# A change to a kernel

A Trainium2 kernel in raw Bass for eight cores. Each change is traced through the code before it is run; then its result is given, and at the end why.

## The inputs

From the reference program:

~~~python
kernel_name = 'mk_conv_preact_d2_conv_nhwc192_fe9032'
_drawn_inputs = setup_inputs
def setup_inputs(seed: int = 0):
    np.random.seed(seed)
    _w = jnp.asarray
    def _rec_inputs():
        import jax
        import jax.numpy as jnp
        _gk = jax.random.key(seed)
        x = -0.0003482 + 1 * jax.random.normal(jax.random.fold_in(_gk, 1), (4, 128, 192, 192), jnp.float32)
        return x
    x = _rec_inputs()
    def _L0_conv_setup():
        import jax, jax.numpy as jnp
        import numpy as np
        K_SIZE = 7
        key = jax.random.key(seed)
        k0, k1, k2, k3 = jax.random.split(key, 4)
        B, C, H, W = (4, 128, 192, 192)
        O, K = (128, K_SIZE)
        x = jax.random.normal(k0, (B, C, H, W), dtype=jnp.float32)
        offsets = jax.random.normal(k1, (B, K, H, W), dtype=jnp.float32) * 0.5
        tumor_center = jax.random.uniform(k2, (B, 2), dtype=jnp.float32) * H
        kernel_w = jax.random.normal(k3, (O * K, C), dtype=jnp.float32) / np.sqrt(C)
        kernel_b = jnp.zeros((O * K,), dtype=jnp.float32)
        return {'x': x, 'offsets': offsets, 'tumor_center': tumor_center, 'kernel_w': kernel_w, 'kernel_b': kernel_b}
    _L0_conv_all = _L0_conv_setup()
    _L0_conv_in = {k: v for k, v in _L0_conv_all.items() if k in ('offsets', 'tumor_center', 'kernel_w', 'kernel_b', )}
    del _L0_conv_all
    def _L1_conv_setup():
        import jax, jax.numpy as jnp
        import numpy as np
        K_SIZE = 7
        key = jax.random.key(seed)
        k0, k1, k2, k3 = jax.random.split(key, 4)
        B, C, H, W = (4, 128, 192, 192)
        O, K = (128, K_SIZE)
        x = jax.random.normal(k0, (B, C, H, W), dtype=jnp.float32)
        offsets = jax.random.normal(k1, (B, K, H, W), dtype=jnp.float32) * 0.5
        tumor_center = jax.random.uniform(k2, (B, 2), dtype=jnp.float32) * H
        kernel_w = jax.random.normal(k3, (O * K, C), dtype=jnp.float32) / np.sqrt(C)
        kernel_b = jnp.zeros((O * K,), dtype=jnp.float32)
        return {'x': x, 'offsets': offsets, 'tumor_center': tumor_center, 'kernel_w': kernel_w, 'kernel_b': kernel_b}
    _L1_conv_all = _L1_conv_setup()
    _L1_conv_in = {k: v for k, v in _L1_conv_all.items() if k in ('offsets', 'tumor_center', 'kernel_w', 'kernel_b', )}
    del _L1_conv_all
    return {
        "x": x,
        "L0_conv_offsets": _L0_conv_in["offsets"],
        "L0_conv_tumor_center": _L0_conv_in["tumor_center"],
        "L0_conv_kernel_w": _L0_conv_in["kernel_w"],
        "L0_conv_kernel_b": _L0_conv_in["kernel_b"],
        "L1_conv_offsets": _L1_conv_in["offsets"],
        "L1_conv_tumor_center": _L1_conv_in["tumor_center"],
        "L1_conv_kernel_w": _L1_conv_in["kernel_w"],
        "L1_conv_kernel_b": _L1_conv_in["kernel_b"],
    }
def setup_inputs(seed=0):
    import zlib
    import numpy as np
    out = dict(_drawn_inputs(seed))
    spreads = {'L0_conv_kernel_b': (0.0, 0.1), 'L1_conv_kernel_b': (0.0, 0.1)}
    factors = {}
    for name, (base, spread) in spreads.items():
        noise = np.random.default_rng([zlib.crc32(name.encode()), seed]).standard_normal(out[name].shape)
        drawn = base * np.exp(spread * noise) if base else spread * noise
        out[name] = jnp.asarray(drawn.astype(out[name].dtype))
    for name, factor in factors.items():
        out[name] = (out[name] * factor).astype(out[name].dtype)
    return out
~~~

## The kernel

This version passes the check below.

~~~python
from contextlib import ExitStack
import concourse.bass as bass
from concourse import mybir
F32 = mybir.dt.float32
F32R = mybir.dt.float32r
BF16 = mybir.dt.bfloat16
ALU = mybir.AluOpType
ACT = mybir.ActivationFunctionType
AX = mybir.AxisListType
CORES = 8
C = 128
TAPS = 7
ALL_GROUPS = 32
EPS = 1e-5
LAYERS = 2
ORDER = '00000011001100110011100110011111'
BATCHES = (((0,), ()), ((1,), ()), ((2, 3), ()), ((4, 5), (0, 1)), ((6, 7), (2, 3)), ((8, 9), (4, 5)), ((10, 11), (6, 7)), ((12, 13), (8, 9)), ((14, 15), (10, 11)), ((), (12, 13)), ((), (14, 15)))
HI0_SLOTS = (-1, -1, -1, 0, 0, 1, 4, 5, 8, 9, 13, 13, 15, 17, 18, 19)
SQUARE0_SLOTS = (-1, -1, 0, 0, 1, 1, 3, 4, 6, 6, 10, 12, 14, 17, 18, 20)
SQUARE1_SLOTS = (2, 2, 3, 5, 7, 9, 11, 12, 14, 16, 21, 21, 25, 25, 27, 28)
HI1_ON_ACT = (15,)
HI1_AHEAD = 2
HI_RING = (6, 4)
LO_RING = 4
S_RING = 2
SPREAD = (0.6, 0.95)
W1_AFTER = 3
EARLY = 2
WARM_UP = (6, 0, 2)
W1_SLOT = 1
SUM1_SLOT = 0
S_BANKS = 3
Z_BANKS = 2
UNITS = 2
STEPS = ("variance", "guarded variance", "inverse", "bias of s", "mean W 1", "correction", "std", "beta")
WINDOW = 7
GAPS = 4
class Plan:
    def __init__(self, groups):
        self.jobs = [(int(layer), ORDER[:p].count(layer)) for p, layer in enumerate(ORDER)]
        assert sorted(self.jobs) == [(layer, g) for layer in range(LAYERS) for g in range(groups)]
        self.slot = {job: p for p, job in enumerate(self.jobs)}
        self.chain_of, self.column, self.chains, columns = {}, {}, [], 0
        for n, batch in enumerate(BATCHES):
            batch_jobs = [(layer, g) for layer in range(LAYERS) for g in batch[layer]]
            for job in batch_jobs:
                self.chain_of[job], self.column[job] = n, columns
                columns += 1
            first = min(self.slot[job] for job in batch_jobs)
            fed = max(max(HI0_SLOTS[g], SQUARE0_SLOTS[g]) if layer == 0 else SQUARE1_SLOTS[g]
                      for layer, g in batch_jobs)
            fed = max(fed, first - 1 - WINDOW)
            if n > 1:
                fed = max(fed, self.chains[-1][2][-1] // GAPS)
            start, gaps = GAPS * (fed + 1), GAPS * (first - fed - 1)
            assert n == 0 or fed < first - 1, (n, fed, first)
            share = SPREAD[gaps > GAPS] * gaps / len(STEPS)
            self.chains.append((fed, first, [start + int(share * i) for i in range(len(STEPS))]))
        self.columns = columns
        self.act = {p: [] for p in range(-1, len(self.jobs))}
        for p, work in self.act.items():
            work += [("hi", 1, g) for g in HI1_ON_ACT if self.slot[1, g] == p + HI1_AHEAD]
            work += [("hi", 0, g) for g in range(groups) if HI0_SLOTS[g] == p]
            work += [("square", 0, g) for g in range(groups) if g > 0 and SQUARE0_SLOTS[g] == p]
            work += [("square", 1, g) for g in range(groups) if SQUARE1_SLOTS[g] == p]
        self.mean_squares = {p: [n for n, chain in enumerate(self.chains) if n > 0 and chain[0] + 1 == p]
                             for p in range(len(self.jobs))}
        self.roots = {(p, i): [] for p in range(len(self.jobs)) for i in range(2)}
        for n, (_, first, gaps) in enumerate(self.chains):
            if n > 0:
                p = gaps[STEPS.index("guarded variance")] // GAPS
                self.roots[(p + 1, 0) if p + 1 < first else (p, 1)].append(n)
    def count(self, kind, layer, g):
        done = 0
        for p in sorted(self.act):
            for k, l, i in self.act[p]:
                done += k == kind
                if (k, l, i) == (kind, layer, g):
                    return done
        raise KeyError((kind, layer, g))
def build(nc, x, w0, b0, w1, b1, out):
    GROUPS, _, N = x.shape
    COUNT = C * N
    S_COLS = N // S_BANKS
    UNIT = N // UNITS
    Z_COLS = UNIT // Z_BANKS
    plan = Plan(GROUPS)
    jobs, slot, chains = plan.jobs, plan.slot, plan.chains
    assert UNITS == 2 and max(S_COLS, Z_COLS) <= 512 and S_COLS * S_BANKS == Z_COLS * Z_BANKS * UNITS == N
    ctx = ExitStack()
    with ctx:
        def sb(name, shape, dt=F32):
            return ctx.enter_context(nc.sbuf_tensor(name, shape, dt))
        def sem(name):
            return ctx.enter_context(nc.semaphore(name))
        x_sb = sb("x_sb", [C, GROUPS, N])
        x_hi = [sb(f"x_hi{l}", [C, HI_RING[l], N], F32R) for l in range(LAYERS)]
        x_lo = sb("x_lo", [C, LO_RING, N], F32R)
        s_sb = sb("s_sb", [C, S_RING, N])
        act_junk = sb("act_junk", [C, 2, N], BF16)
        dve_junk = sb("dve_junk", [C, N], BF16)
        x_sums = sb("x_sums", [C, 2, GROUPS])
        y_sum = sb("y_sum", [C, UNITS, GROUPS])
        x1_squares = sb("x1_squares", [C, GROUPS])
        squared_mean = sb("squared_mean", [C, plan.columns])
        mean_w = sb("mean_w", [C, plan.columns])
        var = sb("var", [C, plan.columns])
        squared_root = sb("squared_root", [C, plan.columns])
        root = sb("root", [C, plan.columns])
        inv_var = sb("inv_var", [C, plan.columns])
        s_bias = sb("s_bias", [C, plan.columns])
        beta = sb("beta", [C, plan.columns])
        w_in = sb("w_in", [C, LAYERS, TAPS * C])
        b_in = sb("b_in", [C, LAYERS, TAPS])
        w_sum = sb("w_sum", [C, LAYERS, C])
        w_row = sb("w_row", [C, LAYERS])
        b_sum = sb("b_sum", [C, LAYERS])
        wt1 = sb("wt1", [C, C])
        wt_hi = sb("wt_hi", [C, LAYERS, C], F32R)
        wt_lo = sb("wt_lo", [C, LAYERS, C], F32R)
        ones = sb("ones", [C, 512], F32R)
        averaging = sb("averaging", [C, C])
        ident = sb("ident", [C, C])
        s_ps = ctx.enter_context(nc.psum_tensor("s_ps", [C, S_BANKS, 512], F32))
        z_ps = ctx.enter_context(nc.psum_tensor("z_ps", [C, UNITS, Z_BANKS, 512], F32))
        stat_ps = ctx.enter_context(nc.psum_tensor("stat_ps", [C, 512], F32))
        turned = (z_ps[:, 0, 0, 0:C], s_ps[:, S_BANKS - 1, S_COLS:S_COLS + C])
        correction = sb("correction", [C, plan.columns])
        std = sb("std", [C, plan.columns])
        raw_var = sb("raw_var", [C, plan.columns])
        x_loaded = [sem(f"x_loaded{g}") for g in range(GROUPS)]
        w_loaded = [sem(f"w_loaded{l}") for l in range(LAYERS)]
        stored = sem("stored")
        ident_ready = sem("ident_ready")
        consts_ready = sem("consts_ready")
        w_summed = [sem(f"w_summed{l}") for l in range(LAYERS)]
        w_turned = sem("w_turned")
        w_hi_ready = sem("w_hi_ready")
        w_ready = sem("w_ready")
        hi_ready = sem("hi_ready")
        hi1_ready = sem("hi1_ready")
        first_lo_ready = sem("first_lo_ready")
        lo_ready = sem("lo_ready")
        squared = sem("squared")
        first_squared = sem("first_squared")
        sums_ready = sem("sums_ready")
        s_ready = sem("s_ready")
        prod_ready = sem("prod_ready")
        y_ready = sem("y_ready")
        added = sem("added")
        stat_ready = sem("stat_ready")
        step_done = sem("step_done")
        mean_squared = sem("mean_squared")
        root_ready = sem("root_ready")
        def wait(e, s, value):
            if value > 0:
                e.wait_ge(s, value)
        def wait_step(e, n, name):
            e.wait_ge(step_done, len(STEPS) * n + STEPS.index(name) + 1)
        def span(n, layer=None):
            first = sum(len(groups) for batch in BATCHES[:n] for groups in batch)
            k0, k1 = (len(groups) for groups in BATCHES[n])
            at, end = {None: (0, k0 + k1), 0: (0, k0), 1: (k0, k0 + k1)}[layer]
            return slice(first + at, first + end), slice(at, end)
        def hi_of(layer, g):
            return x_hi[layer][:, g % HI_RING[layer]]
        def wait_hi(e, layer, g):
            if layer == 1 and g not in HI1_ON_ACT:
                e.wait_ge(hi1_ready, g + 1 - sum(i < g for i in HI1_ON_ACT))
            else:
                e.wait_ge(hi_ready, plan.count("hi", layer, g))
        def wait_hi_free(e, layer, g):
            if g >= HI_RING[layer]:
                e.wait_ge(prod_ready, UNITS * (slot[layer, g - HI_RING[layer]] + 1))
        def unit_of(tile, a):
            return tile[:, UNIT * a:UNIT * (a + 1)].rearrange("p (k n) -> p k n", k=Z_BANKS)
        block = ctx.enter_context(nc.Block())
        @block.sync
        def _(sp):
            for g in range(GROUPS):
                sp.dma_start(x_sb[:, g], x[g]).then_inc(x_loaded[g], 16)
                if g == W1_AFTER:
                    sp.dma_start(w_in[:, 1], w1.rearrange("(o k) c -> o (k c)", k=TAPS)).then_inc(w_loaded[1], 16)
                    sp.dma_start(b_in[:, 1], b1.rearrange("(o k) -> o k", k=TAPS)).then_inc(w_loaded[1], 16)
            for g in range(GROUPS - 1):
                sp.wait_ge(added, UNITS * (slot[1, g] + 1))
                sp.dma_start(out[g], x_sb[:, g]).then_inc(stored, 16)
            last = GROUPS - 1
            for a in range(UNITS):
                part = slice(UNIT * a, UNIT * (a + 1))
                sp.wait_ge(added, UNITS * slot[1, last] + a + 1)
                sp.dma_start(out[last][:, part], x_sb[:, last, part]).then_inc(stored, 16)
            sp.wait_ge(stored, 16 * (GROUPS + UNITS - 1))
        @block.scalar
        def _(act):
            def weights_hi(l):
                nc.scalar.activation(wt_hi[:, l], turned[l], ACT.Copy).then_inc(w_hi_ready, 1)
            def split_hi(layer, g):
                wait_hi_free(act, layer, g)
                if layer == 0:
                    act.wait_ge(x_loaded[g], 16)
                    nc.scalar.activation(hi_of(0, g), x_sb[:, g], ACT.Copy,
                                         accum_out=x_sums[:, 0, g:g + 1]).then_inc(hi_ready, 1)
                else:
                    act.wait_ge(added, UNITS * (slot[0, g] + 1))
                    nc.scalar.activation(hi_of(1, g), x_sb[:, g], ACT.Copy).then_inc(hi_ready, 1)
            def square(layer, g):
                n = plan.count("square", layer, g)
                if layer == 0:
                    act.wait_ge(x_loaded[g], 16)
                else:
                    act.wait_ge(added, UNITS * (slot[0, g] + 1))
                wait(act, squared, n - 2)
                to = x_sums[:, 1, g:g + 1] if layer == 0 else x1_squares[:, g:g + 1]
                nc.scalar.activation(act_junk[:, n % 2], x_sb[:, g], ACT.Square,
                                     accum_out=to).then_inc(squared, 1)
            def square_mean(n):
                of, at = span(n)
                act.wait_ge(stat_ready, n + 1)
                nc.scalar.activation(squared_mean[:, of], stat_ps[:, at], ACT.Square).then_inc(mean_squared, 1)
            def take_root(n):
                of, _ = span(n)
                wait_step(act, n, "guarded variance")
                nc.scalar.activation(root[:, of], var[:, of], ACT.Sqrt).then_inc(root_ready, 1)
                act.wait_ge(root_ready, 2 * n + 1)
                nc.scalar.activation(squared_root[:, of], root[:, of], ACT.Square).then_inc(root_ready, 1)
            def scale_sums(p):
                layer, g = jobs[p]
                column = plan.column[layer, g]
                wait_step(act, plan.chain_of[layer, g], "bias of s")
                act.wait_ge(sums_ready, p + 1)
                wait(act, y_ready, UNITS * (p + 1 - S_RING))
                nc.scalar.activation(s_sb[:, p % S_RING].rearrange("p (k n) -> p k n", k=S_BANKS),
                                     s_ps[:, :, 0:S_COLS], ACT.Identity, scale=inv_var[:, column:column + 1],
                                     bias=s_bias[:, column:column + 1]).then_inc(s_ready, 1)
            act.dma_start(w_in[:, 0], w0.rearrange("(o k) c -> o (k c)", k=TAPS)).then_inc(w_loaded[0], 16)
            act.dma_start(b_in[:, 0], b0.rearrange("(o k) -> o k", k=TAPS)).then_inc(w_loaded[0], 16)
            nc.scalar.preload_act_table(ACT.Sqrt)
            early = plan.act[-1]
            for kind, layer, g in early[:EARLY]:
                if kind == "hi":
                    split_hi(layer, g)
                else:
                    square(layer, g)
            act.wait_ge(w_turned, 1)
            weights_hi(0)
            for kind, layer, g in early[EARLY:]:
                if kind == "hi":
                    split_hi(layer, g)
                else:
                    square(layer, g)
            square_mean(0)
            take_root(0)
            for p in range(len(jobs)):
                if p == W1_SLOT:
                    act.wait_ge(sums_ready, p + 1)
                    nc.scalar.activation(wt1[:], turned[1], ACT.Copy).then_inc(w_hi_ready, 1)
                    weights_hi(1)
                scale_sums(p)
                for n in plan.mean_squares[p]:
                    square_mean(n)
                for n in plan.roots[p, 0]:
                    take_root(n)
                for kind, layer, g in plan.act[p]:
                    if kind == "hi":
                        split_hi(layer, g)
                    else:
                        square(layer, g)
                for n in plan.roots[p, 1]:
                    take_root(n)
        @block.gpsimd
        def _(pool):
            nc.gpsimd.memset(ident[:], 0.0).then_inc(ident_ready, 1)
            pool.wait_ge(ident_ready, 1)
            nc.gpsimd.affine_select(out=ident[:], in_=ident[:], compare_op=ALU.not_equal, fill=1.0, base=0,
                                    pattern=[[-1, C]], channel_multiplier=1).then_inc(ident_ready, 1)
            for p, (layer, g) in enumerate(jobs):
                ahead = p + 1
                if ahead < len(jobs) and jobs[ahead][0] == 1 and jobs[ahead][1] not in HI1_ON_ACT:
                    nxt = jobs[ahead][1]
                    pool.wait_ge(added, UNITS * (slot[0, nxt] + 1))
                    wait_hi_free(pool, 1, nxt)
                    nc.gpsimd.tensor_scalar(hi_of(1, nxt), x_sb[:, nxt], 1.0, 0.0, ALU.mult,
                                            ALU.add).then_inc(hi1_ready, 1)
                if p == W1_SLOT + 1:
                    pool.wait_ge(w_hi_ready, LAYERS + 1)
                    nc.gpsimd.tensor_tensor(wt_lo[:, 1], wt1[:], wt_hi[:, 1].bitcast(F32),
                                            ALU.subtract).then_inc(w_ready, 1)
                if p == 0:
                    continue
                wait_hi(pool, layer, g)
                wait(pool, prod_ready, UNITS * (p + 1 - LO_RING))
                nc.gpsimd.tensor_tensor(x_lo[:, p % LO_RING], x_sb[:, g], hi_of(layer, g).bitcast(F32),
                                        ALU.subtract).then_inc(lo_ready, 1)
        @block.tensor
        def _(pe):
            def turn_weights(l):
                pe.wait_ge(w_summed[l], 1)
                nc.tensor.transpose(turned[l], w_sum[:, l], ident[:]).then_inc(w_turned, 1)
            def add_channels(n):
                wait(pe, step_done, len(STEPS) * n)
                k = sum(len(groups) for groups in BATCHES[n])
                (_, at0), (_, at1) = span(n, 0), span(n, 1)
                mean_and_sq = stat_ps[:, 0:2 * k].rearrange("p (j g) -> p j g", j=2)
                for layer, groups in enumerate(BATCHES[n]):
                    for g in groups:
                        if (layer, g) == (0, 0):
                            pe.wait_ge(first_squared, 1)
                        else:
                            pe.wait_ge(squared, plan.count("square", layer, g))
                    if groups and layer == 0:
                        of = slice(groups[0], groups[-1] + 1)
                        pe.wait_ge(hi_ready, plan.count("hi", 0, groups[-1]))
                        mm = nc.tensor.matmul(mean_and_sq[:, :, at0], averaging[:], x_sums[:, :, of], start=True,
                                              stop=True)
                    if groups and layer == 1:
                        of = slice(groups[0], groups[-1] + 1)
                        pe.wait_ge(y_ready, UNITS * (slot[0, groups[-1]] + 1))
                        sums = (x_sums[:, 0, of], y_sum[:, 0, of], y_sum[:, 1, of])
                        for i, part in enumerate(sums):
                            nc.tensor.matmul(mean_and_sq[:, 0, at1], averaging[:], part, start=i == 0,
                                             stop=i == len(sums) - 1)
                        mm = nc.tensor.matmul(mean_and_sq[:, 1, at1], averaging[:], x1_squares[:, of], start=True,
                                              stop=True)
                mm.then_inc(stat_ready, 1)
            def channel_sums(p):
                layer, g = jobs[p]
                if p == 0:
                    pe.wait_ge(first_lo_ready, 1)
                else:
                    pe.wait_ge(lo_ready, p)
                wait_hi(pe, layer, g)
                wait(pe, s_ready, p)
                if p == W1_SLOT:
                    turn_weights(1)
                for part, tile in enumerate((hi_of(layer, g), x_lo[:, p % LO_RING])):
                    for k in range(S_BANKS):
                        mm = nc.tensor.matmul(s_ps[:, k, 0:S_COLS], ones[:, 0:C], tile[:, S_COLS * k:S_COLS * (k + 1)],
                                              start=part == 0, stop=part == 1)
                mm.then_inc(sums_ready, 1)
            def products(p, a):
                layer, g = jobs[p]
                hi, lo = hi_of(layer, g), x_lo[:, p % LO_RING]
                pe.wait_ge(w_ready, layer + 1)
                wait(pe, added, UNITS * (p - 1) + a + 1)
                terms = ((wt_hi, hi), (wt_hi, lo), (wt_lo, hi))
                for n, (wt, tile) in enumerate(terms):
                    for k in range(Z_BANKS):
                        mm = nc.tensor.matmul(z_ps[:, a, k, 0:Z_COLS], wt[:, layer], unit_of(tile, a)[:, k],
                                              start=n == 0, stop=n == len(terms) - 1)
                mm.then_inc(prod_ready, 1)
            def warm_up(count):
                for _ in range(count):
                    nc.tensor.matmul(z_ps[:, 1, 1], ones[:, 0:C], ones[:], start=True, stop=True)
            pe.wait_ge(consts_ready, 2)
            warm_up(WARM_UP[0])
            pe.wait_ge(ident_ready, 2)
            turn_weights(0)
            warm_up(WARM_UP[1])
            add_channels(0)
            warm_up(WARM_UP[2])
            channel_sums(0)
            for n, chain in enumerate(chains):
                if n > 0 and chain[0] < 0:
                    add_channels(n)
            for p in range(len(jobs)):
                products(p, 0)
                if p + 1 < len(jobs):
                    channel_sums(p + 1)
                products(p, 1)
                for n, chain in enumerate(chains):
                    if n > 0 and chain[0] == p:
                        add_channels(n)
        @block.vector
        def _(dve):
            def sum_taps(l):
                dve.wait_ge(w_loaded[l], 32)
                nc.vector.tensor_reduce(w_sum[:, l], w_in[:, l].rearrange("p (k c) -> p c k", k=TAPS), AX.X,
                                        ALU.add).then_inc(w_summed[l], 1)
                nc.vector.tensor_reduce(b_sum[:, l:l + 1], b_in[:, l], AX.X, ALU.add).then_inc(w_summed[l], 1)
                dve.wait_ge(w_summed[l], 1)
                nc.vector.tensor_reduce(w_row[:, l:l + 1], w_sum[:, l], AX.X, ALU.add).then_inc(w_summed[l], 1)
            def weights_lo():
                dve.wait_ge(w_hi_ready, 1)
                nc.vector.tensor_tensor(wt_lo[:, 0], turned[0], wt_hi[:, 0].bitcast(F32),
                                        ALU.subtract).then_inc(w_ready, 1)
            def step(n, i):
                name = STEPS[i]
                of, at = span(n)
                k = at.stop
                mean_ps, mean_sq = stat_ps[:, 0:k], stat_ps[:, k:2 * k]
                if name == "variance":
                    dve.wait_ge(mean_squared, n + 1)
                    op = nc.vector.scalar_tensor_tensor(out=raw_var[:, of], in0=mean_sq, scalar=EPS,
                                                        in1=squared_mean[:, of], op0=ALU.add, op1=ALU.subtract)
                if name == "guarded variance":
                    wait_step(dve, n, "variance")
                    op = nc.vector.tensor_scalar(var[:, of], raw_var[:, of], EPS, None, ALU.max)
                if name == "inverse":
                    wait_step(dve, n, "guarded variance")
                    op = nc.vector.reciprocal(inv_var[:, of], var[:, of])
                if name == "bias of s":
                    wait_step(dve, n, "inverse")
                    op = nc.vector.scalar_tensor_tensor(out=s_bias[:, of], in0=inv_var[:, of], scalar=-float(C),
                                                        in1=mean_ps, op0=ALU.mult, op1=ALU.mult)
                if name == "mean W 1":
                    for l in range(LAYERS):
                        if BATCHES[n][l]:
                            to, part = span(n, l)
                            dve.wait_ge(w_summed[l], 3)
                            op = nc.vector.tensor_scalar(mean_w[:, to], stat_ps[:, part], w_row[:, l:l + 1], None, ALU.mult)
                if name == "correction":
                    dve.wait_ge(root_ready, 2 * (n + 1))
                    op = nc.vector.scalar_tensor_tensor(out=correction[:, of], in0=inv_var[:, of], scalar=-0.5,
                                                        in1=squared_root[:, of], op0=ALU.mult, op1=ALU.mult)
                if name == "std":
                    wait_step(dve, n, "correction")
                    op = nc.vector.scalar_tensor_tensor(out=std[:, of], in0=correction[:, of], scalar=1.5,
                                                        in1=root[:, of], op0=ALU.add, op1=ALU.mult)
                if name == "beta":
                    wait_step(dve, n, "std")
                    for l in range(LAYERS):
                        if BATCHES[n][l]:
                            to, part = span(n, l)
                            op = nc.vector.scalar_tensor_tensor(
                                out=beta[:, to], in0=std[:, to], scalar=b_sum[:, l:l + 1], in1=mean_w[:, to],
                                op0=ALU.mult, op1=ALU.subtract)
                op.then_inc(step_done, 1)
            def steps_due(gap):
                for n, (_, _, gaps) in enumerate(chains):
                    for i in range(len(STEPS)):
                        if n > 0 and gaps[i] == gap:
                            step(n, i)
            def multiply(p, a):
                layer, g = jobs[p]
                column = plan.column[layer, g]
                dve.wait_ge(s_ready, p + 1)
                dve.wait_ge(prod_ready, UNITS * p + a + 1)
                z = z_ps[:, a, :, 0:Z_COLS]
                nc.vector.scalar_tensor_tensor(out=z, in0=z, scalar=beta[:, column:column + 1],
                                               in1=unit_of(s_sb[:, p % S_RING], a), op0=ALU.add, op1=ALU.mult,
                                               accum_out=None if layer else y_sum[:, a, g:g + 1]).then_inc(y_ready, 1)
            def add(p, a):
                layer, g = jobs[p]
                dve.wait_ge(y_ready, UNITS * p + a + 1)
                z, xs = z_ps[:, a, :, 0:Z_COLS], unit_of(x_sb[:, g], a)
                nc.vector.tensor_tensor(xs, z, xs, ALU.add).then_inc(added, 1)
            nc.vector.memset(ones[:].bitcast(F32), 1.0).then_inc(consts_ready, 1)
            nc.vector.memset(averaging[:], 1.0 / COUNT).then_inc(consts_ready, 1)
            sum_taps(0)
            dve.wait_ge(x_loaded[0], 16)
            nc.vector.scalar_tensor_tensor(out=dve_junk[:], in0=x_sb[:, 0], scalar=1.0, in1=x_sb[:, 0],
                                           op0=ALU.mult, op1=ALU.mult,
                                           accum_out=x_sums[:, 1, 0:1]).then_inc(first_squared, 1)
            wait_hi(dve, *jobs[0])
            nc.vector.tensor_tensor(x_lo[:, 0], x_sb[:, 0], hi_of(0, 0).bitcast(F32),
                                    ALU.subtract).then_inc(first_lo_ready, 1)
            for i in range(len(STEPS)):
                if STEPS[i] == "correction":
                    weights_lo()
                step(0, i)
            for p, (layer, g) in enumerate(jobs):
                if p == SUM1_SLOT:
                    sum_taps(1)
                wait_step(dve, plan.chain_of[layer, g], "beta")
                for a in range(UNITS):
                    multiply(p, a)
                    steps_due(GAPS * p + 2 * a)
                    add(p, a)
                    steps_due(GAPS * p + 2 * a + 1)
def kernel(x, L0_conv_offsets, L0_conv_tumor_center, L0_conv_kernel_w, L0_conv_kernel_b,
           L1_conv_offsets, L1_conv_tumor_center, L1_conv_kernel_w, L1_conv_kernel_b):
    import numpy as np
    import concourse.bacc as bacc
    from concourse.bass_utils import run_bass_kernel_spmd
    x = np.asarray(x)
    B, _, H, W = x.shape
    per_image = CORES // B
    groups, gw = ALL_GROUPS // per_image, W // ALL_GROUPS
    shared = {"w0": L0_conv_kernel_w, "b0": L0_conv_kernel_b, "w1": L1_conv_kernel_w, "b1": L1_conv_kernel_b}
    shared = {n: np.ascontiguousarray(a) for n, a in shared.items()}
    cut = x.reshape(B, C, H, per_image, groups, gw).transpose(0, 3, 4, 1, 2, 5)
    cut = np.ascontiguousarray(cut).reshape(CORES, groups, C, H * gw)
    nc = bacc.Bacc("TRN2", target_bir_lowering=False, num_devices=1, dynamic_dma_scratch_size=4096)
    arrays = {"x": cut[0], **shared}
    aps = [nc.dram_tensor(n, a.shape, mybir.dt.from_np(a.dtype), kind="ExternalInput").ap() for n, a in arrays.items()]
    out = nc.dram_tensor("out", cut[0].shape, mybir.dt.from_np(x.dtype), kind="ExternalOutput").ap()
    build(nc, *aps, out)
    run = run_bass_kernel_spmd(nc, [{"x": cut[i], **shared} for i in range(CORES)], core_ids=list(range(CORES)))
    joined = np.stack([run.results[i]["out"] for i in range(CORES)])
    joined = joined.reshape(B, per_image, groups, C, H, gw).transpose(0, 3, 4, 1, 2, 5)
    return np.ascontiguousarray(joined).reshape(B, C, H, W)
~~~

## The check

Each version is built for the chip and then run in the instruction-level simulator with its race detector on. The run must end, and the outputs must be finite and agree with the reference within bounds. A version can fail by a data race, a semaphore race, a deadlock, NaN or inf, wrong values, a read of memory that it has not written, or a refusal by the build. The simulator fills memory that was never written with NaN and refuses most reads of bytes that still belong to an earlier tile.

## Change 1, to the kernel above

~~~diff
--- before.py
+++ after.py
@@ -32,7 +32,8 @@
 S_BANKS = 3
 Z_BANKS = 2
 UNITS = 2
-STEPS = ("variance", "guarded variance", "inverse", "bias of s", "mean W 1", "correction", "std", "beta")
+STEPS = ("variance", "guarded variance", "inverse", "bias of s", "mean W 1", "second inverse", "correction", "std",
+         "beta")
 WINDOW = 7
 GAPS = 4
 class Plan:
@@ -125,9 +126,8 @@
         z_ps = ctx.enter_context(nc.psum_tensor("z_ps", [C, UNITS, Z_BANKS, 512], F32))
         stat_ps = ctx.enter_context(nc.psum_tensor("stat_ps", [C, 512], F32))
         turned = (z_ps[:, 0, 0, 0:C], s_ps[:, S_BANKS - 1, S_COLS:S_COLS + C])
-        correction = sb("correction", [C, plan.columns])
-        std = sb("std", [C, plan.columns])
-        raw_var = sb("raw_var", [C, plan.columns])
+        names = ("var", "inverse", "correction", "std")
+        chain_ps = stat_ps[:, 64:64 + len(names) * 16].rearrange("p (i k) -> p i k", k=16)
         x_loaded = [sem(f"x_loaded{g}") for g in range(GROUPS)]
         w_loaded = [sem(f"w_loaded{l}") for l in range(LAYERS)]
         stored = sem("stored")
@@ -162,6 +162,8 @@
             k0, k1 = (len(groups) for groups in BATCHES[n])
             at, end = {None: (0, k0 + k1), 0: (0, k0), 1: (k0, k0 + k1)}[layer]
             return slice(first + at, first + end), slice(at, end)
+        def step_ps(name, at):
+            return chain_ps[:, names.index(name), at]
         def hi_of(layer, g):
             return x_hi[layer][:, g % HI_RING[layer]]
         def wait_hi(e, layer, g):
@@ -391,31 +393,34 @@
                 mean_ps, mean_sq = stat_ps[:, 0:k], stat_ps[:, k:2 * k]
                 if name == "variance":
                     dve.wait_ge(mean_squared, n + 1)
-                    op = nc.vector.scalar_tensor_tensor(out=raw_var[:, of], in0=mean_sq, scalar=EPS,
+                    op = nc.vector.scalar_tensor_tensor(out=step_ps("var", at), in0=mean_sq, scalar=EPS,
                                                         in1=squared_mean[:, of], op0=ALU.add, op1=ALU.subtract)
                 if name == "guarded variance":
                     wait_step(dve, n, "variance")
-                    op = nc.vector.tensor_scalar(var[:, of], raw_var[:, of], EPS, None, ALU.max)
+                    op = nc.vector.tensor_scalar(var[:, of], step_ps("var", at), EPS, None, ALU.max)
                 if name == "inverse":
                     wait_step(dve, n, "guarded variance")
                     op = nc.vector.reciprocal(inv_var[:, of], var[:, of])
                 if name == "bias of s":
                     wait_step(dve, n, "inverse")
-                    op = nc.vector.scalar_tensor_tensor(out=s_bias[:, of], in0=inv_var[:, of], scalar=-float(C),
-                                                        in1=mean_ps, op0=ALU.mult, op1=ALU.mult)
+                    op = nc.vector.scalar_tensor_tensor(out=s_bias[:, of], in0=mean_ps, scalar=-float(C),
+                                                        in1=inv_var[:, of], op0=ALU.mult, op1=ALU.mult)
                 if name == "mean W 1":
                     for l in range(LAYERS):
                         if BATCHES[n][l]:
                             to, part = span(n, l)
                             dve.wait_ge(w_summed[l], 3)
                             op = nc.vector.tensor_scalar(mean_w[:, to], stat_ps[:, part], w_row[:, l:l + 1], None, ALU.mult)
+                if name == "second inverse":
+                    op = nc.vector.reciprocal(step_ps("inverse", at), var[:, of])
                 if name == "correction":
+                    wait_step(dve, n, "second inverse")
                     dve.wait_ge(root_ready, 2 * (n + 1))
-                    op = nc.vector.scalar_tensor_tensor(out=correction[:, of], in0=inv_var[:, of], scalar=-0.5,
-                                                        in1=squared_root[:, of], op0=ALU.mult, op1=ALU.mult)
+                    op = nc.vector.scalar_tensor_tensor(out=step_ps("correction", at), in0=step_ps("inverse", at),
+                                                        scalar=-0.5, in1=squared_root[:, of], op0=ALU.mult, op1=ALU.mult)
                 if name == "std":
                     wait_step(dve, n, "correction")
-                    op = nc.vector.scalar_tensor_tensor(out=std[:, of], in0=correction[:, of], scalar=1.5,
+                    op = nc.vector.scalar_tensor_tensor(out=step_ps("std", at), in0=step_ps("correction", at), scalar=1.5,
                                                         in1=root[:, of], op0=ALU.add, op1=ALU.mult)
                 if name == "beta":
                     wait_step(dve, n, "std")
@@ -423,7 +428,7 @@
                         if BATCHES[n][l]:
                             to, part = span(n, l)
                             op = nc.vector.scalar_tensor_tensor(
-                                out=beta[:, to], in0=std[:, to], scalar=b_sum[:, l:l + 1], in1=mean_w[:, to],
+                                out=beta[:, to], in0=step_ps("std", part), scalar=b_sum[:, l:l + 1], in1=mean_w[:, to],
                                 op0=ALU.mult, op1=ALU.subtract)
                 op.then_inc(step_done, 1)
             def steps_due(gap):
~~~

### Trace

**Step 1. The diff, hunk by hunk.**
- `STEPS` grows from 8 to 9 names. "second inverse" sits at index 5, "correction" at 6, "std" at 7 and "beta" at 8. This touches `share`, every gap list, `wait_step` and the PE wait `len(STEPS) * n`.
- SBUF tensors `correction`, `std` and `raw_var` go. `chain_ps` is columns 64 to 127 of `stat_ps`, seen as 4 rows of 16.
- `step_ps(name, at)` picks one row and the batch-local columns.
- Variance, second inverse, correction and std now write PSUM, and their readers read it. "bias of s" swaps in0 and in1. "correction" gains a wait.
- "beta" reads `step_ps("std", part)` instead of `std[:, to]`.

**Step 2. Bytes and names.** The largest batch is 2 + 2 groups, so `at` ends at 4 at most and the matmuls write columns 0 to 7. `chain_ps` rows begin at 64, 80, 96 and 112, each 16 wide, ending at 128 of 512. There is no overlap with `mean_ps` or `mean_sq`. Three SBUF tensors are removed and none added. The lookups use "var", "inverse", "correction" and "std", all present in `names`. No printed line still uses `raw_var`, `correction[...]` or `std[...]`. For chain 3, the layer 0 part is 0:2 and the layer 1 part 2:4; "std" wrote 0:4 through `at`, so both beta reads land on written columns. For chain 9, k0 is 0 and `part` is 0:2, also written.

**Step 3. Operand rules.** The Trainium skill's PSUM page says a VectorE instruction may take at most one tensor input from PSUM, and that a second would be read as zeros.
- variance: in0 `mean_sq` in PSUM, in1 `squared_mean` in SBUF.
- bias of s: `mean_ps` in PSUM, `inv_var` in SBUF.
- second inverse: its one input, `var`, is in SBUF.
- correction: `step_ps("inverse")` in PSUM, `squared_root` in SBUF.
- std: `step_ps("correction")` in PSUM, `root` in SBUF.
- beta: `step_ps("std")` in PSUM, `mean_w` and scalar `b_sum` in SBUF.

No instruction has two PSUM tensor inputs. This explains the separate `inv_var` copy. All outputs are fp32, which meets the 4-byte write rule, and every operand starts at partition 0. ACT and Pool receive no new PSUM operand: `take_root` still reads `var` in SBUF.

**Step 4. Is each same-engine read held until its write lands?** The DVE flush is no visibility fence, so waits are needed. With base 9n:
- guarded variance waits 9n+1 for `step_ps("var")`.
- inverse waits 9n+2 for `var`.
- bias of s waits 9n+3.
- second inverse has no wait of its own, but reads `var`; the queue has already passed 9n+2 at "inverse".
- correction waits 9n+6, exactly the increment of index 5.
- std waits 9n+7 and beta waits 9n+8.

For chain 0 these are 1, 2, 3, 6, 7, 8; for chain 10, 91, 92, 93, 96, 97, 98. Each new read therefore follows a wait on its producer.

**Step 5. Reuse of the four rows by the next chain.** The old tensors had a column per job; now chain n+1 overwrites chain n. Row "var" is read by guarded variance of n, finished before the queue passed 9n+8. Rows "inverse" and "correction" were read by steps 6 and 7, also below that count. Row "std" is read by beta n, and std of n+1 first waits 9(n+1)+7, which includes beta n's increment. Where beta is two instructions, only the second increments, but the first is ahead of it in the strict FIFO VectorE queue. The reuse has no open pair.

**Step 6. Can PE or ACT touch bank `stat_ps` while DVE writes it?** The rule is by bank × quadrant, so disjoint columns do not help. `add_channels(n)` begins with `wait(pe, step_done, len(STEPS) * n)`: 9 for chain 1, 45 for chain 5, 90 for chain 10. That covers beta n-1, including its new PSUM reads. Its last matmul increments `stat_ready`; `square_mean(n)` waits n+1, reads the bank, and increments `mean_squared`. "variance" waits `mean_squared` n+1 before the first DVE access of chain n. `square_mean(n+1)` cannot start until PE passes 9(n+1). The bank goes PE, ACT, DVE, PE in strict turns.

**Step 7. Do `start=True` matmuls harm the DVE data?** They clear written-bits over the whole bank, not its data. No matmul accumulates onto columns 64 to 127, and every row is rewritten in each chain before it is read. The cleared bits matter to nobody here.

**Step 8. Does the ninth step break the schedule?** The fed values and gap lists, by hand:
- n=1: fed -1, first 1, 4 gaps, share 0.6·4/9 = 0.267; gaps 0,0,0,0,1,1,1,1,2.
- n=2: fed 0, first 2; 4,4,4,4,5,5,5,5,6.
- n=3: fed 2, first 4; 12,12,12,12,13,13,13,13,14.
- n=4: fed 5, first 8, 8 gaps, share 0.844; 24,24,25,26,27,28,29,29,30.
- n=5: fed 9, first 12; 40 to 46. n=6: fed 13, first 16; 56 to 62.
- n=7: fed 17, first 20; 72 to 78. n=8: fed 21, first 24; 88 to 94. n=9: fed 25, first 28; 104 to 110.
- n=10: fed 28, first 30; 116 to 118.

Last-step slots are 0, 1, 3, 7, 11, 15, 19, 23, 27, 29, never above the next fed. The assert `fed < first - 1` holds throughout. Chains do not interleave, so the cumulative count stays valid.

**Step 9. Deadlock at the root wait.** Chain 1's correction, at gap 1, waits `root_ready` 4; ACT runs `take_root(1)` at the end of slot 0, after `hi` 3 and 4 and squares 2 and 3, which wait only on loads and earlier squares. For chain 4, guarded variance is at gap 24, so the root is at (7, 0), right after `scale_sums(7)`. Correction is at gap 29, past `multiply(7, 0)`, which already needed `s_ready` 8. Chain 10's root follows `split_hi(1, 15)`, needing `prod_ready` 56 and `added` 54, both past by slot 29. PE's wait for 18 in `add_channels(2)` is met by beta at gap 2, after `multiply(0, 1)`, whose products PE has already issued. No cycle forms.

**Step 10. Values.** The second reciprocal gives the same bits as `inv_var`. Scaling by -128 is exact, so the swapped bias order changes nothing. Correction, std and beta keep their formulas. Chain 0 runs `weights_lo()` before index 6, after ACT's `weights_hi(0)`, still well ordered.

**Step 11. Weighing.** No fault stands. The riskiest new access is beta's read of bank `stat_ps` just ahead of PE's next matmul; `wait(pe, step_done, len(STEPS) * n)` closes it. The forecast is a pass, with small doubt over how the simulator treats DVE-written columns in that bank.

Verdict before the run: it passes the check (chance of passing: 91 in 100).

### Result

The version passed the check.

## Why change 1 passed

A near version failed with a data race:

~~~text
PsumBankConflict: PSUM bank conflict (core 0): Activation READ(stat_ps) and the earlier DVE READ(stat_ps) both use PSUM bank 7, partitions 0-31, and nothing orders them: the earlier instruction is DVE instruction #10 and engine Activation is only synchronized with DVE instructions through #9.
Prior Instruction I-1514 : DVE Reciprocal wait:S[step_done]>=2 out=[dt.float32@inv_var_set:[[32, 128], [1, 1]]] in=[dt.float32@stat_ps_set+80:[[512, 128], [1, 1]]]  update:S[step_done]++1
[cut]
~~~

From that version to this one (the hunks that bear on the fault; 2 others are left out):

~~~diff
--- before.py
+++ after.py
@@ -105,4 +106,6 @@
         squared_mean = sb("squared_mean", [C, plan.columns])
         mean_w = sb("mean_w", [C, plan.columns])
+        var = sb("var", [C, plan.columns])
+        squared_root = sb("squared_root", [C, plan.columns])
         root = sb("root", [C, plan.columns])
         inv_var = sb("inv_var", [C, plan.columns])
@@ -124,5 +127,5 @@
         stat_ps = ctx.enter_context(nc.psum_tensor("stat_ps", [C, 512], F32))
         turned = (z_ps[:, 0, 0, 0:C], s_ps[:, S_BANKS - 1, S_COLS:S_COLS + C])
-        names = ("var", "guarded var", "squared root", "correction", "std")
+        names = ("var", "inverse", "correction", "std")
         chain_ps = stat_ps[:, 64:64 + len(names) * 16].rearrange("p (i k) -> p i k", k=16)
         x_loaded = [sem(f"x_loaded{g}") for g in range(GROUPS)]
@@ -219,9 +222,9 @@
                 nc.scalar.activation(squared_mean[:, of], stat_ps[:, at], ACT.Square).then_inc(mean_squared, 1)
             def take_root(n):
-                of, at = span(n)
+                of, _ = span(n)
                 wait_step(act, n, "guarded variance")
-                nc.scalar.activation(root[:, of], step_ps("guarded var", at), ACT.Sqrt).then_inc(root_ready, 1)
+                nc.scalar.activation(root[:, of], var[:, of], ACT.Sqrt).then_inc(root_ready, 1)
                 act.wait_ge(root_ready, 2 * n + 1)
-                nc.scalar.activation(step_ps("squared root", at), root[:, of], ACT.Square).then_inc(root_ready, 1)
+                nc.scalar.activation(squared_root[:, of], root[:, of], ACT.Square).then_inc(root_ready, 1)
             def scale_sums(p):
                 layer, g = jobs[p]
@@ -395,8 +398,8 @@
                 if name == "guarded variance":
                     wait_step(dve, n, "variance")
-                    op = nc.vector.tensor_scalar(step_ps("guarded var", at), step_ps("var", at), EPS, None, ALU.max)
+                    op = nc.vector.tensor_scalar(var[:, of], step_ps("var", at), EPS, None, ALU.max)
                 if name == "inverse":
                     wait_step(dve, n, "guarded variance")
-                    op = nc.vector.reciprocal(inv_var[:, of], step_ps("guarded var", at))
+                    op = nc.vector.reciprocal(inv_var[:, of], var[:, of])
                 if name == "bias of s":
                     wait_step(dve, n, "inverse")
~~~

The easiest place to break was PSUM bank sharing between ACT and DVE, because this change puts DVE chain values in the bank of `stat_ps`. In the near version `take_root` waited only for "guarded variance" and then read `step_ps("guarded var", at)`. Meanwhile DVE's "inverse" read the same columns.

The message names that DVE instruction: a Reciprocal with `S[step_done]>=2`, output `inv_var`, input at `stat_ps_set+80`. It says Activation is synchronized only through #9, while this is #10. The ACT instruction is cut from the message, but the count fits one read. "guarded variance" is the DVE instruction just before "inverse", so #9, and the Sqrt of `take_root` is the ACT read of `stat_ps` that waits for exactly that step. Two reads collide as well: by the message and by the PSUM page, two engines must not use one bank and quadrant unordered.

Here `var` is an SBUF tensor, written by "guarded variance". Both `nc.vector.reciprocal(inv_var[:, of], var[:, of])` and the Sqrt read it there, and Square writes SBUF `squared_root`. The same wait is then enough. ACT's one remaining access to the bank is `square_mean(n)`. It follows `stat_ready`, whose matmuls follow `wait(pe, step_done, len(STEPS) * n)`, and DVE enters only after `mean_squared`.

The trace in hindsight. The forecast was right. Step 6 decided it, with the turns PE, ACT, DVE, PE on the bank. Step 3 supplied the fact it depends on: `take_root` "still reads `var` in SBUF". The recount confirms the gap lists of chains 1 to 10, the last-step slots 0 to 29, and the waits 4, 18, 54 and 56. Step 11 named beta's read as the riskiest access; the near run shows that the concurrent inverse and root were another sharp place, which steps 3 and 6 together close. The result settles, for the simulator, the doubt about DVE-written columns in that bank. No run on a chip is shown.

To carry over. When intermediate values move from SBUF into a PSUM bank, list every engine that reads or writes that bank and check that each pair, reads against reads included, is ordered by a semaphore. A wait for the producer does not order two consumers on different engines.
